# Vision block: self-attention, clustering and MLP with group normalisation

A Trainium2 kernel in Tile, and a series of changes to it. Each change is traced through the code, then its result is given.

For each of four batches `weighting` walks 64 units, eight key groups for each of eight 512-query blocks: TensorE makes scores ahead of use, ScalarE copies them to SBUF tiles and takes exponentials, VectorE keeps the maxima, and GpSimd forms sums. Seven of the eight groups of a block are weighed by a seven-product scheme and the last by plain matmuls, into four PSUM tiles `av`. Score tiles rotate through ten slots of `spool` and one slot of `swap`, which the MLP weights take over near the end of a batch. The dictionary `at` says in which unit and part each half of a later unit is scored, and `tail` reloads the input and the stored blocks and adds them. The code runs under `tc.manual_schedule()`; waits between engines and for slots come from the tracked accesses to tiles.

## The inputs

The reference program's inputs, by name, type and shape:

~~~text
x: float32 [4, 256, 64, 64]
L0_conv_wq: float32 [32, 256]
L0_conv_bq: float32 [32]
L0_conv_wk: float32 [32, 256]
L0_conv_bk: float32 [32]
L0_conv_wv: float32 [256, 256]
L0_conv_bv: float32 [256]
L0_conv_gamma: float32 [1]
L1_conv_gn1_w: float32 [256]
L1_conv_gn1_b: float32 [256]
L1_conv_f_w: float32 [96, 256]
L1_conv_f_b: float32 [96]
L1_conv_v_w: float32 [96, 256]
L1_conv_v_b: float32 [96]
L1_conv_proj_w: float32 [256, 96]
L1_conv_proj_b: float32 [256]
L1_conv_sim_alpha: float32 []
L1_conv_sim_beta: float32 []
L1_conv_ls1: float32 [256]
L1_conv_gn2_w: float32 [256]
L1_conv_gn2_b: float32 [256]
L1_conv_mlp_w1: float32 [1024, 256]
L1_conv_mlp_b1: float32 [1024]
L1_conv_mlp_w2: float32 [256, 1024]
L1_conv_mlp_b2: float32 [256]
L1_conv_ls2: float32 [256]
L1_conv_dw_w: float32 [256]
L1_conv_dw_g: float32 [256]
L1_conv_dw_b: float32 [256]
L1_conv_dw_m: float32 [256]
L1_conv_dw_v: float32 [256]
L1_conv_pw_w: float32 [256, 256]
L1_conv_pw_g: float32 [256]
L1_conv_pw_b: float32 [256]
L1_conv_pw_m: float32 [256]
L1_conv_pw_v: float32 [256]
~~~

## The kernel

This version passes the check below. Parts that the changes do not touch are left out, as marked.

~~~python
from contextlib import ExitStack
import concourse.bass as bass
import concourse.tile as tile
from concourse import mybir
from concourse.masks import make_identity
from concourse._compat import with_exitstack
F32 = mybir.dt.float32
F32R = mybir.dt.float32r
AF = mybir.ActivationFunctionType
ALU = mybir.AluOpType
AX = mybir.AxisListType
P = 128
B, C, H, W = 4, 256, 64, 64
N = H * W
KC = C // P
NB = 512
NBLK = N // NB
XT = 1024
D = 32
HEADS, HD = 4, 24
ED = HEADS * HD
HID = 4 * C
GN_EPS = 1e-5
BN_EPS = 1e-3
L2_EPS = 1e-12
RG, GRP = 4, N // NB
LEAD, SLOTS = 10, 10
SEVEN = 7
QW = NB // 2
B21, B11, B12, B22 = range(4)
PAIR = slice(B11, B12 + 1), slice(B21, B22 + 1, 3)
PC = [
# ... lines 33 to 35 left out
PV = {"b1": 0, "f_b": 8, "bq": 9, "bk": 10, "alpha": 11, "beta": 12, "gamma": 13}
NPV = 14
K_H4, K_H64, K_BD, K_POOL = 0, 4, 68, 164
NK = 676
# ... lines 40 to 57 left out
):
    nc = tc.nc
    PSUM = bass.MemoryType.PSUM
    const = ctx.enter_context(tc.tile_pool(name="const", bufs=1))
    big = ctx.enter_context(tc.tile_pool(name="big", bufs=1))
    spool = ctx.enter_context(tc.tile_pool(name="spool", bufs=3 + SLOTS))
    swap = ctx.enter_context(tc.tile_pool(name="swap", bufs=1))
    work = ctx.enter_context(tc.tile_pool(name="work", bufs=2))
    small = ctx.enter_context(tc.tile_pool(name="small", bufs=2))
    ps_s = ctx.enter_context(tc.tile_pool(name="ps_s", bufs=2, space=PSUM))
    ps_a = ctx.enter_context(tc.tile_pool(name="ps_a", bufs=1, space=PSUM))
    ps_m = ctx.enter_context(tc.tile_pool(name="ps_m", bufs=2, space=PSUM))
    dram = ctx.enter_context(tc.tile_pool(name="dram", bufs=2, space=bass.MemoryType.DRAM))
    def everywhere(dst, rows, name):
        d = dram.tile([NB], F32, tag="row", name=f"row_{name}")
        nc.sync.dma_start(out=d.rearrange("(a b) -> a b", b=D), in_=rows)
        nc.sync.dma_start(out=dst, in_=d.partition_broadcast(P))
    def load_x(b, t, dma=nc.sync):
        xb = x[b].rearrange("(k p) h w -> p k (h w)", p=P)
        xt = spool.tile([P, KC, XT], F32, tag="s", name=f"x_{b}_{t}")
        for k in range(KC):
            dma.dma_start(out=xt[:, k, :], in_=xb[:, k, t * XT : (t + 1) * XT])
        return xt
    probe = const.tile([P, 1], F32, name="probe")
    nc.gpsimd.memset(probe, 1.0)
    behind = []
    def loaded(name, ap, shape):
        t = const.tile(shape, F32, name=name)
        behind.append(lambda: nc.sync.dma_start(out=t, in_=ap))
        return t
    xs0 = [load_x(0, 0)]
    wqk_s = const.tile([P, KC, 2, D], F32, name="wqk_s")
    for k in range(KC):
        nc.scalar.dma_start(out=wqk_s[:, k], in_=wqk[k * P : (k + 1) * P, :, :D])
    wv_s = const.tile([P, KC, C], F32, name="wv_s")
    nc.sync.dma_start(out=wv_s, in_=wv.rearrange("(k p) m -> p k m", p=P))
    bqk_s = const.tile([P, 2], F32, name="bqk_s")
# ... lines 95 to 104 left out
    pool_w = const.tile([P, 8, 32], F32, name="pool_w")
# ... lines 106 to 113 left out
    def load_mix(b):
        own_w["mix"] = swap.tile([P, KC, 2, 2 * ED + 32], F32, tag="mix", name=f"mix_{b}")
        for f in range(2):
            nc.sync.dma_start(
                out=own_w["mix"][:, :, f, 16 : 16 + 2 * ED],
                in_=wfv.rearrange("(k p) m -> p k m", p=P),
            )
    fvb = const.tile([P, 2 * ED], F32, name="fvb")
    wproj_s = const.tile([ED + 1, C], F32, name="wproj_s")
# ... lines 123 to 134 left out
    ident = const.tile([P, P], F32, name="ident")
    make_identity(nc, ident)
    ones = const.tile([P, P], F32, name="ones")
    nc.gpsimd.memset(ones, 1.0)
    avg = const.tile([P, P], F32, name="avg")
    nc.gpsimd.memset(avg, 1.0 / P)
    left = const.tile([P, P], F32, name="left")
    nc.vector.tensor_tensor(left, ident, avg, ALU.subtract)
    rank = const.tile([P, 4], F32, name="rank")
    for m in range(4):
        nc.gpsimd.memset(rank[:, m : m + 1], 4.0 - m)
    def par(name, k=None):
        i = PC.index(name)
        return pc_s[:, :, i] if k is None else pc_s[:, k, i : i + 1]
    def pvc(name, p=P, off=0):
        i = PV[name] + off
        return pv_s[:p, i : i + 1]
    def rsqrt(dst, src, eps, meanwhile=lambda: None):
        nc.vector.tensor_scalar(dst, src, eps, None, ALU.add)
        nc.scalar.activation(dst, dst, AF.Sqrt)
        meanwhile()
        nc.vector.reciprocal(dst, dst)
    dw_d = const.tile([P, KC], F32, name="dw_d")
    dw_e = const.tile([P, KC], F32, name="dw_e")
    pw_s = const.tile([P, KC], F32, name="pw_s")
    pw_e = const.tile([P, KC], F32, name="pw_e")
    lsb1 = const.tile([P, KC], F32, name="lsb1")
    ab = const.tile([P, 2], F32, name="ab")
    wf_t = const.tile([ED, C], F32, name="wf_t")
    fb_w = pv_s[:ED, PV["f_b"] : PV["f_b"] + 1].to_broadcast([ED, P])
    def load_mlp(b):
        w1_s = own_w["w1"] = swap.tile([P, KC, HID], F32, tag="w1", name=f"w1_{b}")
        w2_s = own_w["w2"] = swap.tile([P, HID // P, C], F32, tag="w2", name=f"w2_{b}")
        nc.sync.dma_start(out=w1_s, in_=w1.rearrange("(k p) m -> p k m", p=P))
        nc.sync.dma_start(out=w2_s, in_=w2.rearrange("(k p) m -> p k m", p=P))
        own_w["q"] = [
            w1_s[:, k, h * HID // 2 : (h + 1) * HID // 2] for k in range(KC) for h in range(2)
        ]
    def turn_mlp():
        _, w_cd, _, w_d = own_w["q"]
        nc.gpsimd.tensor_tensor(w_cd, w_cd, w_d, ALU.add)
        nc.gpsimd.tensor_scalar(w_d, w_d, -1.0, None, ALU.mult)
    def derived():
# ... lines 178 to 180 left out
        ):
            rsqrt(s, par(v), BN_EPS)
            nc.vector.tensor_tensor(s, s, par(g), ALU.mult)
            nc.vector.tensor_tensor(e, s, par(m), ALU.mult)
            nc.vector.tensor_tensor(e, par(b_), e, ALU.subtract)
        nc.vector.tensor_tensor(dw_d, dw_d, par("dw_w"), ALU.mult)
        nc.vector.tensor_tensor(lsb1, par("ls2"), par("mlp_b2"), ALU.mult)
# ... lines 188 to 191 left out
        tps = ps_s.tile([P, 2, NB], F32, tag="s", name="wf_p")[:, 0]
        for k in range(KC):
            nc.tensor.transpose(
                tps[:ED, k * P : (k + 1) * P], own_w["mix"][:, k, 0, 16 : 16 + ED], ident
            )
        nc.tensor.matmul(tps[:, C : C + ED], fb_w, ident[:ED, :ED], start=True, stop=True)
        nc.vector.tensor_copy(wf_t, tps[:ED, :C])
        nc.vector.tensor_copy(fvb[:, :ED], tps[:, C : C + ED])
    gab = const.tile([P, 2 * KC], F32, name="gab")
    def table(f):
        nc.scalar.activation(probe, probe, f)
    def group_norm(b, which, stats, fill, between=lambda: None, meanwhile=lambda: None):
        nm = f"{which}_{b}"
        mv = small.tile([P, 2], F32, tag="mv", name=f"mv_{nm}")
        nc.vector.bn_aggr(mv, stats.rearrange("p i s -> p (i s)"))
        ps1 = ps_a.tile([P, NB], F32, tag="a0", name=f"gnm_{nm}")
# ... lines 208 to 210 left out
        dv = small.tile([P, 2], F32, tag="dv", name=f"dv_{nm}")
# ... lines 212 to 217 left out
        ps2 = ps_a.tile([P, NB], F32, tag="a1", name=f"gnv_{nm}")
        nc.tensor.matmul(ps2[:, 0:1], avg, mv[:, 1:2], start=True, stop=True)
        rstd = small.tile([P, 1], F32, tag="rstd", name=f"rstd_{nm}")
        rsqrt(rstd, ps2[:, 0:1], GN_EPS, meanwhile)
        fill(3 if which == "gn1" else 2)
        ga = small.tile([P, KC], F32, tag="ga", name=f"ga_{nm}")
        gb = small.tile([P, KC], F32, tag="gb", name=f"gb_{nm}")
        nc.vector.tensor_scalar(ga, par(f"{which}_w"), rstd, None, ALU.mult)
        nc.vector.scalar_tensor_tensor(gb, ga, dv[:, 1:2], par(f"{which}_b"), ALU.mult, ALU.add)
        return ga, gb
    def block(tiles, k, nb):
        o = (nb % 2) * NB
        return tiles[nb // 2][:, k, o : o + NB]
    class Parts:
        pass
    def attention(b, xs, ys):
        own = {}
        stats = small.tile([P, 2 * NBLK, 6], F32, tag="stats", name=f"st1_{b}")
        cells = small.tile([P, KC, NBLK, 4], F32, tag="cells", name=f"cells_{b}")
# ... lines 237 to 248 left out
        def halves_of(which, i, hi, lo, ps, dma=nc.sync):
            col = 1 if which == "k" else 0
            if which not in own:
                own[which] = dram.tile([NBLK // RG, P, 4, NB], F32, tag=which, name=f"{which}_{b}")
# ... lines 253 to 261 left out
        def stacked(which, nb):
            i, r = divmod(nb, RG)
            return own[which][i, r * D : (r + 1) * D].rearrange("d c n -> (d c) n")
        def staged(name, which, dma=nc.sync):
            st = spool.tile([P, 4, NB], F32R, tag="s", name=f"st_{b}_{name}")
            ps = ps_s.tile([P, 2, NB], F32, tag="s", name=f"pr_{b}_{name}")
            for j, (w, i) in enumerate(which):
                projected(w, i, ps[:, j])
            for j, (w, i) in enumerate(which):
                halves_of(w, i, st[:, 2 * j], st[:, 2 * j + 1], ps[:, j], dma)
        def halved(which, i):
            ps = ps_m.tile([P, NB], F32, tag="m", name=f"{which}p_{b}_{i}")
            parts = [
                big.tile([P, NB], F32R, tag="k", bufs=2, name=f"hl{j}_{which}_{b}_{i}")
                for j in range(2)
            ]
            projected(which, i, ps)
            halves_of(which, i, *parts, ps)
        vps = {}
        def v_half(i):
            if i == 0:
                own["v"] = big.tile([P, N // P, C], F32, tag="v", name=f"v_{b}")
            if i % 2 == 0:
                vps[0] = ps_m.tile([P, 2, C], F32, tag="m", name=f"vp_{b}_{i // 2}")
# ... lines 286 to 294 left out
            if i % 2:
                nc.scalar.copy(own["v"][:, i - 1 : i + 1, :], vps[0])
        def v_pair(i):
            v_half(2 * i)
            v_half(2 * i + 1)
        def q_block(nb):
            qs[nb] = work.tile([P, NB], F32R, tag="q", name=f"q_{b}_{nb}")
            nc.sync.dma_start(out=qs[nb].bitcast(F32), in_=stacked("q", nb))
        def k_unit(u):
            g = u % GRP
            ks[u] = big.tile([P, NB], F32R, tag="k", bufs=2, name=f"k_{b}_{u}")
            nc.sync.dma_start(out=ks[u].bitcast(F32), in_=stacked("k", g))
        def begun(u):
            nb, g = divmod(u, GRP)
            if u + 1 < units:
                k_unit(u + 1)
            pool, tag = (swap, "w1") if u % (SLOTS + 1) == SLOTS else (spool, "s")
            slots[u] = pool.tile([P, 4, 2, QW], F32, tag=tag, name=f"s_{b}_{u}")
            if g == 0:
                tops[nb] = work.tile([P, 2, NB], F32, tag="top", bufs=1, name=f"top_{b}_{nb}")
        def products(u, h):
            sc = ps_s.tile([P, 2, NB], F32, tag="s", name=f"sc_{b}_{u}_{h}")
            k_s = ks[u]
            for r in range(2):
                nc.tensor.matmul(
                    sc[:, r, :],
                    k_s[:, (2 * h + r) * P : (2 * h + r + 1) * P],
                    qs[u // GRP],
                    start=True,
                    stop=True,
                )
            return sc
        def tiles(t):
            return t.rearrange("p r (h n) -> p r h n", h=2)
        def kept(u, h, sc):
            nc.scalar.copy(slots[u][:, PAIR[h]].rearrange("p h r n -> p r h n"), tiles(sc))
        def half(u, h):
            nb, g = divmod(u, GRP)
# ... lines 333 to 354 left out
            def tile_of(h, i):
                return s[:, PAIR[h], i]
            def top_of(i):
                return top[:, i].rearrange("p (h n) -> p h n", h=2)
# ... lines 359 to 365 left out
        def fold(nb):
            top = tops[nb]
            nc.vector.tensor_tensor(top[:, 0], top[:, 0], top[:, 1], ALU.max)
        def across(nb, tag="w2"):
            top = tops.pop(nb)
            tp = ps_m.tile([P, 4, P], F32, tag="m", name=f"tt_{b}_{nb}")
            for j in range(4):
                nc.tensor.transpose(tp[:, j, :], top[:, 0, j * P : (j + 1) * P], ident)
            mx = small.tile([P, 4], F32, tag="mx", name=f"mx_{b}_{nb}")
            nc.vector.tensor_reduce(mx, tp, AX.X, ALU.max)
            dg = work.tile([P, 4, P], F32, tag=tag, bufs=1, name=f"dg_{b}_{nb}")
            nc.vector.tensor_tensor(
# ... lines 378 to 383 left out
        def spare():
            if "w2" not in own:
                own["w2"] = swap.tile([P, 7, P], F32, tag="w2", name=f"few_{b}")
                nc.gpsimd.memset(own["w2"][:, :3], 0.0)
            return own["w2"]
        def reduced(src, flipped, low, op, copy=nc.vector.tensor_copy):
            nc.vector.transpose(flipped, src)
            nc.vector.tensor_reduce(
                low[:, :16], flipped.rearrange("p (c n) -> p c n", n=D), AX.X, op
            )
            yield
            four = low[:D, D : D + 64].rearrange("p (r c) -> p r c", r=4)
            for r in range(4):
                copy(four[:, r], low[r * D : (r + 1) * D, :16])
            yield
            one = low[:D, 3 * D : 4 * D]
            nc.vector.tensor_reduce(
                one[:, :16], low[:D, D : D + 64].rearrange("p (r c) -> p c r", r=4), AX.X, op
            )
            yield one
        def rows(one, low, dst, name):
            nc.vector.transpose(low[:D, :D], one)
            everywhere(dst, low[:16, :D], name)
        def highest(nb):
            top = tops.pop(nb)
            low = spare()[:, nb % 2]
            *_, one = reduced(top[:, 0], top[:, 1], low, ALU.max)
            mb = work.tile([P, NB], F32, tag="w2", bufs=1, name=f"mr_{b}_{nb}")
            rows(one, low, mb, f"mx_{b}_{nb}")
            return mb
        def known(mb):
            nc.scalar.copy(own["hold"][:, 0], mb)
        def spread(nb, dg):
            own["hold"] = ps_s.tile([P, 2, NB], F32, tag="s", name=f"hold_{b}")
            nc.tensor.matmul(
                own["hold"][:, 0], ones, dg.rearrange("p j n -> p (j n)"), start=True, stop=True
            )
        def exps(u):
            s = slots[u]
            mb = own["hold"][:, 0].rearrange("p (h n) -> p h n", h=2).unsqueeze(2)
            for j in range(2):
                sh = s[:, PAIR[j]]
                nc.vector.tensor_tensor(sh, sh, mb.to_broadcast([P, 2, 2, QW]), ALU.subtract)
            if u % GRP < SEVEN:
                b12 = own["hold"][:, 1].rearrange("p (r n) -> p r n", r=2)
                nc.scalar.activation(b12, s[:, B12], AF.Exp)
                nc.scalar.activation(s[:, B11], s[:, B11], AF.Exp)
            else:
                nc.scalar.activation(s[:, PAIR[0]], s[:, PAIR[0]], AF.Exp)
            nc.scalar.activation(s[:, PAIR[1]], s[:, PAIR[1]], AF.Exp)
        def plus(out, x, y, op=ALU.add):
            nc.gpsimd.tensor_tensor(out, x, y, op)
        def factors(u):
            nb, g = divmod(u, GRP)
            s = slots[u]
            if g == 0:
                accs[nb] = work.tile([P, 2, 2, QW], F32, tag="acc", bufs=1, name=f"acc_{b}_{nb}")
            one, both = accs[nb][:, 0], accs[nb][:, 1]
            if g >= SEVEN:
                if g == SEVEN:
                    plus(both, both, one, ALU.subtract)
                for acc, q in ((both, B11), (one, B12), (both, B21), (one, B22)):
                    plus(acc, acc, s[:, q])
                return
            b12 = own["hold"][:, 1].rearrange("p (r n) -> p r n", r=2).unsqueeze(1)
            t31[u] = work.tile([P, 2, 2, QW], F32, tag="t13", name=f"t13_{b}_{u}")
            t4s[u] = work.tile([P, 2, QW], F32, tag="t4", bufs=1, name=f"t4_{b}_{u}")
            nc.vector.tensor_tensor(
                t31[u], s[:, B11 : B22 + 1 : 2], b12.to_broadcast([P, 2, 2, QW]), ALU.add
            )
            plus(s[:, B12], t31[u][:, 1], s[:, B11])
            plus(t4s[u], s[:, B12], s[:, B21])
            if g == 0:
                plus(both, s[:, B12], s[:, B21])
            else:
                plus(one, t31[u - 1][:, 1] if g == 1 else one, t31[u][:, 1])
                plus(both, both, t4s[u])
        def left(g):
            v = own["v"][:, RG * g : RG * (g + 1)].rearrange("p (j r) (h n) -> p j h r n", j=2, h=2)
            return v[:, 0, 0], v[:, 1, 0], v[:, 0, 1], v[:, 1, 1]
        def sums(g):
            if "sums" not in own:
                own["sums"] = [
                    spool.tile([P, GRP, 2, P], F32, tag="s", name=f"sum{j}_{b}") for j in range(3)
# ... lines 468 to 470 left out
            return [
                lambda: plus(s3, a21, a11, ALU.subtract),
                lambda: plus(a21, a22, a21, ALU.subtract),
                lambda: plus(s2, a21, a11),
                lambda: plus(s4, a12, s2, ALU.subtract),
            ]
        def weigh(u, av, part):
            g, s = u % GRP, slots[u]
            if g >= SEVEN:
                c = part // 2
                for t in (0, 1) if part % 2 == 0 else (2, 3):
                    apart = c == 1 and g == SEVEN and t == 0
                    for h in (slice(0, 1), slice(1, 2)) if apart else (slice(0, 2),):
                        nc.tensor.matmul(
                            av[2 + c].rearrange("p (h n) -> p h n", h=2)[:, h],
                            own["v"][:, RG * g + t, c * P : (c + 1) * P],
                            s[:, PAIR[t // 2], t % 2][:, h],
                            start=False,
                            stop=(g == GRP - 1 and t == RG - 1),
                        )
                return
            a11, a12, a21, a22 = left(g)
            s2, s3, s4 = (t[:, g] for t in own["sums"])
            terms = {
                1: (0, 0, a11, s[:, B11]),
                5: (0, 1, a21, t31[u][:, 0]),
                7: (1, 1, s3, t31[u][:, 1]),
                2: (2, 0, a12, s[:, B21]),
                6: (1, 0, s2, s[:, B12]),
                4: (3, 0, a22, t4s[u]),
                3: (2, 1, s4, s[:, B22]),
            }
            for i in ((1, 5), (7, 2), (6, 4), (3,))[part]:
                bank, half_, a, t = terms[i]
                for r in range(2):
                    nc.tensor.matmul(
                        av[bank][:, half_ * QW : (half_ + 1) * QW],
                        a[:, r],
                        t[:, r],
                        start=(g == 0 and r == 0 and i in (1, 7, 2, 4)),
                        stop=(g == SEVEN - 1 and r == 1 and i in (5, 6)),
                    )
        def gather(nb):
            acc = accs.pop(nb)
            rdens[nb] = work.tile([P, NB], F32, tag="rden", bufs=1, name=f"rden_{b}_{nb}")
            for h in range(2):
                plus(rdens[nb][:, h * QW : (h + 1) * QW], acc[:, 1 - h, 0], acc[:, 1 - h, 1])
        def clear(nb, av):
            t = ts[nb] = work.tile([P, 4, QW], F32, tag="t", bufs=1, name=f"t_{b}_{nb}")
            def two(bank):
                return bank.rearrange("p (h n) -> p h n", h=2)
            nc.scalar.activation(t[:, ::3], two(av[0]), AF.Identity, scale=pvc("gamma"))
            nc.scalar.activation(t[:, 1:3], two(av[1]), AF.Identity, scale=pvc("gamma"))
            plus(t[:, 1], t[:, 1], t[:, 0], ALU.subtract)
            plus(t[:, 3], t[:, 1], t[:, 3], ALU.subtract)
            plus(t[:, 1], t[:, 1], t[:, 2])
            plus(t[:, 2], t[:, 2], t[:, 3])
        def complete(nb, av):
            t = ts[nb]
            for dst, src, op in (
                (t[:, ::3], av[2].rearrange("p (h n) -> p h n", h=2), ALU.add),
                (t[:, 1], av[3][:, :QW], ALU.subtract),
                (t[:, 2], av[3][:, QW:], ALU.add),
            ):
                nc.vector.scalar_tensor_tensor(dst, src, pvc("gamma"), dst, ALU.mult, op)
        def total(nb):
            few = spare()
            low = few[:, 2]
            flipped = few[:, 3:].rearrange("p a n -> p (a n)")
            steps = reduced(rdens[nb], flipped, low, ALU.add, nc.scalar.copy)
            next(steps)
            yield
            next(steps)
            yield
            one = next(steps)
            nc.vector.reciprocal(one[:, :16], one[:, :16])
            rows(one, low, rdens[nb], f"rd_{b}_{nb}")
            yield
        def over(nb):
            rden = rdens[nb].rearrange("p (h n) -> p h n", h=2).unsqueeze(2)
            return rden.to_broadcast([P, 2, 2, QW])
        def leave(nb):
            t = ts[nb].rearrange("p (h k) n -> p h k n", h=2)
            nc.gpsimd.tensor_tensor(t, t, over(nb), ALU.mult)
            if "t" not in own:
                own["t"] = dram.tile([NBLK // 2, P, KC, 2, NB], F32, tag="t", name=f"att_{b}")
            if nb < NBLK - 2:
                t = ts.pop(nb)
                for k in range(KC):
                    nc.sync.dma_start(out=own["t"][nb // 2][:, k, nb % 2], in_=rows_of(t, k))
        def rows_of(t, k):
            return t[:, ::3] if k == 0 else t[:, 1:3]
        def load(i):
            ys.append(load_x(b, i))
        def back(i):
            t = own["back", i] = spool.tile([P, KC, XT], F32, tag="s", name=f"tb_{b}_{i}")
            nc.sync.dma_start(out=t, in_=own["t"][i].rearrange("p k b n -> p k (b n)"))
        def join(y, t, k):
            nc.vector.scalar_tensor_tensor(y, y, gbv[:, k : k + 1], t, ALU.add, ALU.add)
        def add(i):
            t = own.pop(("back", i))
            for k in range(KC):
                join(ys[i][:, k], t[:, k], k)
        def add_one(nb):
            t = ts.pop(nb)
            for k in range(KC):
                y = block(ys, k, nb).rearrange("p (h n) -> p h n", h=2)
                join(y, rows_of(t, k), k)
        def seen(nb):
            for c in range(KC):
                nc.vector.bn_stats(stats[:, 2 * nb + c, :], block(ys, c, nb))
        def pooled(nb):
            o = (nb % 2) * NB
            nc.vector.tensor_reduce(
                cells[:, :, nb, :],
                ys[nb // 2][:, :, o : o + NB].rearrange("p k (h a w) -> p k a h w", h=8, a=4),
                AX.XY,
                ALU.add,
            )
        units = NBLK * GRP
        dgs, t31, t4s = {}, {}, {}
        def alone():
# ... lines 593 to 604 left out
            for u in range(GRP):
# ... lines 606 to 611 left out
                v_pair(u + GRP)
                if u % 2 and 4 + u // 2 < SEVEN:
                    for f in sums(4 + u // 2):
                        f()
# ... lines 616 to 621 left out
            factors(0)
            score(GRP)
        def maximum():
            dgs["dg"] = across(0, "t")
        def first():
            spread(0, dgs["dg"])
        at = {}
        def due_at(u, part, p, h):
            at.setdefault((u, part), []).append((p, h))
        for u in range(6, units - LEAD):
            due_at(u, 0, u + LEAD, 0)
            due_at(u, 2, u + LEAD, 1)
        for i in range(8 if b else 7):
            q = (14 * i + 10) // 5, (14 * i + 17) // 5
            if not b:
                q = 3 * i + 2, (6 * i + 7) // 2
            for h in range(2):
                due_at(*divmod(q[h], RG), GRP + i + (b == 0), h)
        def due(u, part):
            todo = []
            for p, h in at.get((u, part), ()):
                todo.append(half(p, h))
                if h and p % GRP == GRP - 1:
                    todo.append(lambda nb=p // GRP: fold(nb))
            return todo
        def weighting(next_x, fill, early, begin):
            mb, av, den = None, None, iter(())
            def tail(u):
                for at_u, f in (
                    (units - 10, lambda: (load(0), back(0))),
                    (units - 9, lambda: load(1)),
                    (units - 8, lambda: (add(0), back(1), load(2))),
                    (units - 7, lambda: (seen(0), pooled(0), seen(1), load(3))),
                    (units - 6, lambda: (pooled(1), add(1), back(2))),
                    (units - 5, lambda: (seen(2), pooled(2), next_x(), next_x())),
                    (units - 4, lambda: (seen(3), pooled(3), add(2), load_mix(b), next_x(), b == B - 1 and load_mlp(b))),
                    (units - 3, lambda: (seen(4), pooled(4), seen(5), add_one(6), next_x(), begin())),
                    (units - 2, lambda: (pooled(5), seen(6), pooled(6), b < B - 1 and load_mlp(b))),
                    (units - 1, lambda: b == B - 1 and turn_mlp()),
                ):
                    if u == at_u:
                        f()
            for u in range(units):
                nb, g = divmod(u, GRP)
                more = nb + 1 < NBLK
                if g == 0:
                    av = [
                        pool.tile([P, NB], F32, tag=tag, name=f"av{c}_{b}_{nb}")
                        for c, (pool, tag) in enumerate(
                            ((ps_a, "a0"), (ps_a, "a1"), (ps_m, "m"), (ps_m, "m"))
                        )
                    ]
                maxima = due(u, 0)
                if g == SEVEN:
                    clear(nb, av)
                if g == GRP - 1:
                    gather(nb)
                    if more:
                        known(mb)
                if g + 1 < GRP or more:
                    exps(u + 1)
                for f in maxima:
                    f()
                next(den, None)
                weigh(u, av, 0)
                for f in due(u, 1):
                    f()
                weigh(u, av, 1)
                maxima = due(u, 2)
                if g + 1 < GRP or more:
                    factors(u + 1)
                for f in maxima:
                    f()
                weigh(u, av, 2)
                for f in due(u, 3):
                    f()
                if nb and g == 1:
                    den = total(nb - 1)
                    next(den)
                if nb and g == 4:
                    leave(nb - 1)
                if g == GRP - 3 and more:
                    mb = highest(nb + 1)
                weigh(u, av, 3)
                if u == 1:
                    early()
                if g == 3 and nb + 2 < NBLK:
                    q_block(nb + 2)
                if g == GRP - 1 and more:
                    complete(nb, av)
                tail(u)
            nb = NBLK - 1
            table(AF.Sqrt)
            two = ps_s.tile([P, 2, NB], F32, tag="s", name=f"den_{b}_{nb}")
            den, inv = two[:, 0], two[:, 1]
            for j in range(4):
                nc.tensor.matmul(
                    den[j * D : (j + 1) * D, :P],
                    ones[:, :D],
                    rdens[nb][:, j * P : (j + 1) * P],
# ... lines 722 to 724 left out
            complete(nb, av)
            fill(2)
            rec = work.tile([P, P], F32, tag="top", bufs=1, name=f"rec_{b}_{nb}")
            nc.vector.reciprocal(rec, den[:, :P])
            for j in range(4):
                nc.tensor.matmul(
# ... lines 731 to 735 left out
                )
            nc.scalar.copy(rdens[nb], inv)
            fill(6)
            t = ts[nb].rearrange("p (h k) n -> p h k n", h=2)
            nc.vector.tensor_tensor(t, t, over(nb), ALU.mult)
            add_one(nb)
            seen(nb)
            return stats, cells, lambda: pooled(nb)
        parts = Parts()
        parts.ys, parts.alone, parts.weighting = ys, alone, weighting
# ... lines 746 to 758 left out
    def cluster(b, ys, stats, cells, rest, fill, gelu, nxt, maxima, turn):
        pool = small.tile([P, KC, 4, 4], F32, tag="pool", bufs=1, name=f"pool_{b}")
        def pooling():
            rows = cells.rearrange("p k (r two) a -> p k r two a", two=2)
            nc.vector.tensor_tensor(pool, rows[:, :, :, 0], rows[:, :, :, 1], ALU.add)
            nc.vector.tensor_scalar(pool, pool, 1.0 / 256, None, ALU.mult)
        ga, gb = group_norm(b, "gn1", stats, fill, rest, pooling)
        xns, mix = {}, own_w["mix"]
        def norm(nb):
            xns[nb] = xn = work.tile(
# ... lines 769 to 782 left out
        pcen = ps_a.tile([P, NB], F32, tag="a0", name=f"pcen_{b}")
# ... lines 784 to 791 left out
        cen = small.tile([P, 2, 2, 2, 2], F32, tag="cen", bufs=1, name=f"cen_{b}")
# ... lines 793 to 801 left out
        scr = work.tile([P, 2 * NB], F32, tag="top", bufs=1, name=f"scr_{b}")
# ... lines 803 to 817 left out
        wc = ps_a.tile([P, 4, 64], F32, tag="a1", name=f"wc_{b}")
        lens = ps_a.tile([P, NB], F32, tag="a0", name=f"len_{b}")
# ... lines 820 to 834 left out
        dot_b = small.tile([P, 64], F32, tag="dotb", bufs=1, name=f"dotb_{b}")
# ... lines 836 to 838 left out
        vf = [
            spool.tile([P, 2, 4, 2 * ED], F32, tag="s", name=f"vf_{b}_{i}") for i in range(4)
        ]
        prns = [small.tile([P, 64], F32, tag="prn", name=f"prn_{b}_{f}") for f in range(2)]
        sgs = [
            work.tile([P, NB // 2], F32, tag=f"w{f}", bufs=1, name=f"sg_{b}_{f}") for f in range(2)
        ]
        sim = spool.tile([P, 8, 4, 32], F32, tag="s", name=f"sim_{b}")
        nc.gpsimd.memset(sim[:, :, :, 16:], 0.0)
        nc.gpsimd.memset(sim[:, :, :, 16:17], 1.0)
        def folded(t):
            return t.rearrange("p (q j s) -> p q j s", q=2, j=8)
        def quad(t):
            return t.rearrange("p (c m) -> p c m", m=4)
        def over_m(t):
            return t.unsqueeze(2).to_broadcast([P, 64, 4])
# ... lines 855 to 862 left out
        def affine(f):
            nc.vector.tensor_scalar(sgs[f], sgs[f], 0.5, 0.5, ALU.mult, ALU.add)
# ... lines 865 to 873 left out
        def weights(f):
            s = sim[:, :, 2 * f : 2 * f + 2, :16].rearrange("p j q s -> p q j s")
            nc.vector.tensor_tensor(
                s, folded(sgs[f]), folded(oh[:, f * 256 : (f + 1) * 256]), ALU.mult
            )
# ... lines 879 to 896 left out
        for nb in range(NBLK):
# ... lines 898 to 903 left out
            ps = ps_s.tile([P, 2, 2, C], F32, tag="s", name=f"fv_{b}_{nb}")
# ... lines 905 to 931 left out
        agg_p = ps_a.tile([P, NB], F32, tag="a0", name=f"agg_{b}")
# ... lines 933 to 960 left out
        cnt_p = ps_a.tile([P, NB], F32, tag="a1", name=f"cnt_{b}")
# ... lines 962 to 966 left out
        sim_t = work.tile([P, 2, NB], F32, tag="t", bufs=1, name=f"simt_{b}")
        def turned(hb):
            tp = ps_s.tile([P, 2, NB], F32, tag="s", name=f"tp_{b}_{hb}")[:, 0, :]
# ... lines 970 to 977 left out
        aggt = ps_a.tile([P, NB], F32, tag="a1", name=f"aggt_{b}")
# ... lines 979 to 988 left out
        gp = ps_a.tile([P, NB], F32, tag="a0", name=f"gp_{b}")
# ... lines 990 to 996 left out
        g_s = work.tile([P, C], F32, tag="acc", bufs=1, name=f"g_{b}")
        nc.scalar.copy(g_s, gp[:, :C])
        fill(1)
        stats2 = small.tile([P, 2 * NBLK, 6], F32, tag="stats", name=f"st2_{b}")
        pieces = {}
        def seen(hb, c):
            for q in range(4):
                nc.vector.bn_stats(stats2[:, 4 * q + 2 * hb + c, :], pieces[hb, c, q])
        def products(*jobs):
# ... lines 1006 to 1014 left out
            for (hb, c, q), bank in jobs:
# ... lines 1016 to 1027 left out
                else:
                    add = work.tile(
# ... lines 1030 to 1035 left out
        def pair(hb, c, q):
            two = ps_s.tile([P, 2, NB], F32, tag="s", name=f"op_{b}_{hb}_{c}_{q}")
            return [((hb, c, q + i), two[:, i, :]) for i in range(2)]
        def single(hb, c, q):
            return (hb, c, q), ps_a.tile(
                [P, NB], F32, tag=f"a{q % 2}", name=f"op_{b}_{hb}_{c}_{q}"
            )
# ... lines 1043 to 1061 left out
    def late_block(b, y, gab):
# ... lines 1063 to 1065 left out
        def begin():
            held["x"] = spool.tile([P, 2, KC, NB], F32, tag="s", name=f"xl_{b}")
            held["y"] = spool.tile([P, 2, KC, NB], F32, tag="s", name=f"yl_{b}")
            for k in range(KC):
                nc.gpsimd.tensor_copy(held["y"][:, 0, k], y[k])
                nc.scalar.activation(
                    held["x"][:, 0, k],
                    y[k],
                    AF.Identity,
                    scale=gab[:, k : k + 1],
                    bias=gab[:, KC + k : KC + k + 1],
                )
            x = held["x"]
            nc.gpsimd.tensor_tensor(x[:, 1, 0], x[:, 0, 0], x[:, 0, 1], ALU.subtract)
        def hidden(j):
            return held["h", j // 4][:, j % 4]
        def first(j, k):
            if k == 0:
                if j % 4 == 0:
                    held["h", j // 4] = spool.tile([P, 4, NB], F32, tag="s", name=f"hl_{b}_{j}")
                held["p"] = ps_m.tile([P, NB], F32, tag="m", name=f"hlp_{b}_{j}")
# ... lines 1087 to 1096 left out
        def gelu(i):
            for j in range(4 * i, 4 * i + 4):
                nc.scalar.activation(hidden(j), hidden(j), AF.Gelu_apprx_tanh)
        def second(j, c):
            if j == 0:
                held["a", c] = ps_m.tile([P, NB], F32, tag="m", name=f"mol_{b}_{c}")
# ... lines 1103 to 1109 left out
            if j == HID // P - 1:
                t = work.tile([P, NB], F32, tag=f"w{c}", bufs=1, name=f"tl_{b}_{c}")
# ... lines 1112 to 1123 left out
        def last(c, k):
            if k == 0:
                held["p"] = ps_m.tile([P, NB], F32, tag="m", name=f"pwl_{b}_{c}")
# ... lines 1127 to 1149 left out
    def quarters_w2():
        t = own_w["w2"]
        return t[:, :h_n, :P], t[:, h_n:, :P], t[:, :h_n, P:], t[:, h_n:, P:]
    def turn_w2(b, kept):
        a11, _, a21, a22 = quarters_w2()
        w7 = work.tile([P, h_n, P], F32, tag="rden", bufs=1, name=f"w2_7_{b}")
        nc.gpsimd.tensor_tensor(w7, a21, a11, ALU.subtract)
        s1 = work.tile([P, h_n, P], F32, tag="q", name=f"w2_1_{b}") if kept else a21
        nc.gpsimd.tensor_tensor(s1, a21, a22, ALU.subtract)
        s2 = work.tile([P, h_n, P], F32, tag="q", name=f"w2_2_{b}")
        nc.gpsimd.tensor_tensor(s2, s1, a11, ALU.subtract)
        return s1, s2, w7
    def mlp(b, ys, stats2, fill, nxt, blocks, turned, maxima):
        W_A, W_CD, W_B, W_D = own_w["q"]
# ... lines 1164 to 1166 left out
        w_bcd, w_bac, w_abcd = (
            work.tile([P, HID // 2], F32, tag=f"w{i}", bufs=1, name=f"{n}_{b}")
# ... lines 1169 to 1173 left out
        few = swap.tile([P, h_n + 3, P], F32, tag="mix", name=f"w2_3_{b}")
# ... lines 1175 to 1181 left out
        HB = NB // 2
        def norm(nb, eng):
            pairs[nb] = pr = spool.tile([P, 2, KC, NB], F32, tag="s", name=f"xn2_{b}_{nb}")
# ... lines 1185 to 1204 left out
        def quarters(t):
            return t[:, 0, :HB], t[:, 0, HB:], t[:, 1, :HB], t[:, 1, HB:]
        def last(nb, beside, eng):
            zs = pairs.pop(nb)
            eng.tensor_tensor(zs[:, 0, 1], zs[:, 1, 0], zs[:, 1, 1], ALU.subtract)
            if beside:
                ps = [
                    ps_m.tile([P, NB], F32, tag="m", name=f"pw{c}_{b}_{nb}") for c in range(KC)
                ]
            else:
                two = ps_s.tile([P, 2, NB], F32, tag="s", name=f"pw_{b}_{nb}")
# ... lines 1216 to 1228 left out
        def rectified(c, o_s, src):
            nc.scalar.activation(
                o_s, src, AF.Relu, scale=pw_s[:, c : c + 1], bias=pw_e[:, c : c + 1]
            )
        def leave(nb, c, o_s):
            nc.sync.dma_start(out=ob[:, c, nb * NB : (nb + 1) * NB], in_=o_s)
        def factors(eng, src, dst):
            e, f, g, h = quarters(src)
            t2, t4, t3, _ = quarters(dst)
            yield eng.tensor_tensor(f, f, e, ALU.subtract)
            yield eng.tensor_tensor(t2, h, f, ALU.subtract)
            yield eng.tensor_tensor(t3, e, t2, ALU.subtract)
            yield eng.tensor_tensor(t4, t2, g, ALU.subtract)
        def left_factors():
            yield nc.gpsimd.tensor_tensor(pw_abcd, pw_q[1], pw_q[0], ALU.subtract)
            yield nc.gpsimd.tensor_tensor(pw_bac, pw_abcd, pw_q[3], ALU.add)
            yield nc.gpsimd.tensor_tensor(pw_bcd, pw_q[2], pw_abcd, ALU.subtract)
        for _ in norm(0, nc.vector):
            pass
        def product(out, w, j, x):
            nc.tensor.matmul(out, w[:, j * P : (j + 1) * P], x, start=True, stop=True)
# ... lines 1250 to 1259 left out
        def second_by_seven(nb, acc, hs, j, own, ahead):
            h1, h2, h3, h4 = quarters(hs)
            one, end = j == 0, j == h_n - 1
            x, y, z, w = acc
            def q(bank, half, a, t, start=False, stop=False):
                return nc.tensor.matmul(
                    bank[:, half * HB : (half + 1) * HB], a[:, j], t, start=start, stop=stop
                )
# ... lines 1268 to 1288 left out
        def early(nb, acc):
            yb = block(ys, 0, nb)
            nc.scalar.copy(quarters(pairs[nb][:, 1])[0], acc[1][:, :HB])
            nc.vector.scalar_tensor_tensor(yb, acc[0], par("ls2", 0), yb, ALU.mult, ALU.add)
        def first(nb, j, todo, slots, meanwhile=lambda: None):
            hs = work.tile([P, 2, NB], F32, tag=("t", "acc")[j % 2], bufs=1, name=f"hs_{b}_{nb}_{j}")
            def gelu(i, src):
                nc.scalar.activation(
                    src, src, AF.Gelu_apprx_tanh, bias=pvc("b1", P, j + 4 * (i > 1))
                )
# ... lines 1299 to 1303 left out
        def pointwise(nb):
            zs = pairs.pop(nb)
            outs, spent = quarters(zs[:, 1]), quarters(zs[:, 0])
            dst = outs[0], spent[0], spent[2], outs[3]
            def done(i, src):
                c = i // 2
                rectified(c, outs[i], src)
                if i % 2 == 0:
                    leave(nb, c, zs[:, 1, c])
            ws = (pw_q[0], pw_abcd, pw_q[1], pw_bac, pw_bcd, pw_q[2], pw_q[3])
            seven(f"{nb}_pw", ws, zs[:, 1], zs[:, 0], dst, done, iter(()), (0,) * 4)
        def seven(n, ws, src, sums, dst, act, todo, slots, meanwhile=lambda: None):
# ... lines 1316 to 1319 left out
            def banks(i):
                return ps_s.tile([P, 2, NB], F32, tag="s", name=f"h{i}_{b}_{n}")
            def plus(dst, ps, term):
                nc.vector.tensor_tensor(dst, ps, term, ALU.add)
                if drips:
                    drips.pop(0)()
            def mo(i):
                for _ in range(slots[i]):
                    next(todo, None)
            def product(out, w, x):
                nc.tensor.matmul(out, w, x, start=True, stop=True)
# ... lines 1331 to 1370 left out
            def scaled(y, term, c):
                nc.vector.scalar_tensor_tensor(y, term, par("ls2", c), y, ALU.mult, ALU.add)
# ... lines 1373 to 1399 left out
        def hook():
            while hooks:
                hooks.pop(0)()
        def rest():
            if maxima:
                maxima.pop(0)()
# ... lines 1406 to 1411 left out
        for nb in range(blocks):
            end = nb == blocks - 1
            for j in range(4):
# ... lines 1415 to 1429 left out
                if j == 0:
                    if nb:
                        rectify = finish(nb - 1, acc)
                    acc = [
                        ps_a.tile([P, NB], F32, tag=f"a{c}", name=f"mo{c}_{b}_{nb}")
                        for c in range(KC)
                    ]
                    if not end:
                        acc += [
                            ps_m.tile([P, NB], F32, tag="m", name=f"mo{c}_{b}_{nb}")
# ... lines 1440 to 1490 left out
        if blocks < NBLK:
            y = []
            for k in range(KC):
                y.append(work.tile([P, NB], F32, tag=f"w{k}", bufs=1, name=f"y_{b}_{k}"))
# ... lines 1495 to 1498 left out
    def filler(todo):
        def fill(n):
            for _ in range(min(n, len(todo))):
                todo.pop(0)()
        return fill
    with tc.manual_schedule():
# ... lines 1505 to 1507 left out
        for b in range(B):
            xs1 = []
            nxt = attention(b + 1, xs1, []) if b + 1 < B else None
            def next_x():
                if nxt:
                    xs1.append(load_x(b + 1, len(xs1)))
            begin, todo, gelu = late or (
                lambda: None,
                list(nxt.projections) if nxt else [],
                lambda i: None,
            )
            fill = filler(todo)
            stats, cells, rest = here.weighting(
                next_x, fill, (lambda: None) if b else derived, begin
            )
            turned = []
            def turn():
                if nxt:
                    turn_mlp()
                turned.extend(turn_w2(b, not nxt))
            maxima = []
            stats2 = cluster(b, here.ys, stats, cells, rest, fill, gelu, nxt, maxima, turn)
            late = mlp(b, here.ys, stats2, fill, nxt, NBLK - (b == B - 2), turned, maxima)
            here = nxt
def _laid_out(i):
    import numpy as np
    f = np.float32
    def T(a):
        return np.ascontiguousarray(np.asarray(a).T)
# ... lines 1537 to 1555 left out
    cst[:ED, K_H64 : K_H64 + 64] = np.tile(np.repeat(h4, 4, axis=1), (1, 4))
# ... lines 1557 to 1577 left out
def kernel(**inputs):
# ... lines 1579 to 1582 left out
    for name, a in _laid_out(inputs).items():
        arrays[f"in_{name}"] = a
        args.append(
            nc.dram_tensor(f"in_{name}", a.shape, mybir.dt.from_np(a.dtype), kind="ExternalInput").ap()
        )
    args.append(nc.dram_tensor("out_0", (B, C, H, W), F32, kind="ExternalOutput").ap())
# ... lines 1589 to 1593 left out
~~~

## The check

Each version is built for the chip and then run in the instruction-level simulator with its race detector on. The run must end, and the outputs must be finite and agree with the reference within bounds. A version can fail by a data race (a PSUM bank conflict among them), a semaphore race, a deadlock, NaN or inf, wrong values, a read of memory that it has not written, or a refusal by the build. The simulator fills memory that was never written with NaN and refuses most reads of bytes that still belong to an earlier tile. Tile gives a tile its slot at its first write; tiles of one tag take their slots in the order in which the code first writes them, while other ready work may be reordered; a deadlock over slots is found when the kernel is built.

## Change 1, to the kernel above

~~~diff
--- before.py
+++ after.py
@@ -308,7 +308,9 @@
             nb, g = divmod(u, GRP)
             if u + 1 < units:
                 k_unit(u + 1)
-            pool, tag = (swap, "w1") if u % (SLOTS + 1) == SLOTS else (spool, "s")
+            pool, tag = {SLOTS: (swap, "w1"), SLOTS + 1: (swap, "w2")}.get(
+                u % (SLOTS + 2), (spool, "s")
+            )
             slots[u] = pool.tile([P, 4, 2, QW], F32, tag=tag, name=f"s_{b}_{u}")
             if g == 0:
                 tops[nb] = work.tile([P, 2, NB], F32, tag="top", bufs=1, name=f"top_{b}_{nb}")
@@ -382,10 +384,10 @@
             )
             return dg
         def spare():
-            if "w2" not in own:
-                own["w2"] = swap.tile([P, 7, P], F32, tag="w2", name=f"few_{b}")
-                nc.gpsimd.memset(own["w2"][:, :3], 0.0)
-            return own["w2"]
+            if "few" not in own:
+                own["few"] = swap.tile([P, 7, P], F32, tag="mix", name=f"few_{b}")
+                nc.gpsimd.memset(own["few"][:, :3], 0.0)
+            return own["few"]
         def reduced(src, flipped, low, op, copy=nc.vector.tensor_copy):
             nc.vector.transpose(flipped, src)
             nc.vector.tensor_reduce(
~~~

The change lengthens the rotation of score tiles from eleven to twelve by adding the `swap` tag "w2", and moves the small `few` tile of `spare` from "w2" to the tag "mix". Two things are to be checked: whether every score tile in "w2" is written and last read clear of the `w2_s` weights that share its slot, and whether `few` lives wholly between the uses of "mix" around it.

Where `u % (SLOTS + 2)` is 11, the tile goes to `(swap, "w2")`: units 11, 23, 35, 47 and 59. It takes 8,192 bytes per partition, as `w2_s` does. Unit 11 is due in unit 2 of a batch, after every call of the previous `mlp`; the late block's pieces begin at unit 61. Unit 23 and its successors p are due in unit p - 10, after `weigh` has finished p - 12. Unit 59 is last read by `weigh(59, ...)`; `load_mlp` runs in unit 60 in the last batch and in 62 otherwise. Eleven consecutive units put at most ten tiles in `spool`, which with three `sums` tiles is its 13 slots.

`few` and `mix` both take 3,584 bytes. In batch 0 `derived` reads the first `mix` in unit 1; in later batches `mlp` has issued its reads of the "mix" tile. `spare` is first called by `highest(1)` in unit 5. Its last user is `total(6)`, with steps in units 57, 58 and 59; block 7 uses `two` in PSUM. `load_mix(b)` follows in unit 60 and waits for that last read.

Verdict: it passes the check.

Result: the version passed the check.

## Change 2, to the kernel above

~~~diff
--- before.py
+++ after.py
@@ -189,7 +189,7 @@
         nc.vector.tensor_tensor(dw_e, dw_e, lsb1, ALU.add)
         nc.vector.tensor_scalar(gbv, gbv, pvc("gamma"), None, ALU.mult)
         nc.vector.tensor_scalar(ab, pv_s[:, PV["alpha"] : PV["alpha"] + 2], 0.5, None, ALU.mult)
-        tps = ps_s.tile([P, 2, NB], F32, tag="s", name="wf_p")[:, 0]
+        tps = ps_m.tile([P, NB], F32, tag="m", name="wf_p")
         for k in range(KC):
             nc.tensor.transpose(
                 tps[:ED, k * P : (k + 1) * P], own_w["mix"][:, k, 0, 16 : 16 + ED], ident
@@ -479,15 +479,13 @@
             if g >= SEVEN:
                 c = part // 2
                 for t in (0, 1) if part % 2 == 0 else (2, 3):
-                    apart = c == 1 and g == SEVEN and t == 0
-                    for h in (slice(0, 1), slice(1, 2)) if apart else (slice(0, 2),):
-                        nc.tensor.matmul(
-                            av[2 + c].rearrange("p (h n) -> p h n", h=2)[:, h],
-                            own["v"][:, RG * g + t, c * P : (c + 1) * P],
-                            s[:, PAIR[t // 2], t % 2][:, h],
-                            start=False,
-                            stop=(g == GRP - 1 and t == RG - 1),
-                        )
+                    nc.tensor.matmul(
+                        av[2 + c],
+                        own["v"][:, RG * g + t, c * P : (c + 1) * P],
+                        s[:, PAIR[t // 2], t % 2],
+                        start=False,
+                        stop=(g == GRP - 1 and t == RG - 1),
+                    )
                 return
             a11, a12, a21, a22 = left(g)
             s2, s3, s4 = (t[:, g] for t in own["sums"])
@@ -654,10 +652,9 @@
                     (units - 7, lambda: (seen(0), pooled(0), seen(1), load(3))),
                     (units - 6, lambda: (pooled(1), add(1), back(2))),
                     (units - 5, lambda: (seen(2), pooled(2), next_x(), next_x())),
-                    (units - 4, lambda: (seen(3), pooled(3), add(2), load_mix(b), next_x(), b == B - 1 and load_mlp(b))),
+                    (units - 4, lambda: (seen(3), pooled(3), add(2), load_mix(b), next_x())),
                     (units - 3, lambda: (seen(4), pooled(4), seen(5), add_one(6), next_x(), begin())),
-                    (units - 2, lambda: (pooled(5), seen(6), pooled(6), b < B - 1 and load_mlp(b))),
-                    (units - 1, lambda: b == B - 1 and turn_mlp()),
+                    (units - 2, lambda: (pooled(5), seen(6), pooled(6), load_mlp(b))),
                 ):
                     if u == at_u:
                         f()
@@ -1522,8 +1519,7 @@
             )
             turned = []
             def turn():
-                if nxt:
-                    turn_mlp()
+                turn_mlp()
                 turned.extend(turn_w2(b, not nxt))
             maxima = []
             stats2 = cluster(b, here.ys, stats, cells, rest, fill, gelu, nxt, maxima, turn)
~~~

The change moves `wf_p` to `ps_m`, merges the split matmul into `av[3]`, and runs `load_mlp` and `turn_mlp` of the last batch where the other batches run them. Two things are to be checked: whether `ps_m` has an "m" slot for `wf_p` when `early()` runs at `u == 1`, and whether the merged matmul adds to the written half of `av[3]` and overwrites the other.

`ps_m` has two "m" slots. In unit 0 `weigh` writes `av[2]` (terms 2 and 3) and `av[3]` (term 4), so both are taken. Their last reader is `complete(0, av)`, in unit 7. In batch 0 `early` is `derived`, called `if u == 1`, and its transposes are the first writes of `wf_p`: zero of two slots are free.

The transposes wait for a slot. The slot waits for `complete(0, av)`. That waits for the matmuls of `weigh` in units 2 to 7. Those are written behind the transposes on TensorE, and `tc.manual_schedule()` keeps that order, so the circle is closed. The products of unit 11, due in unit 2, are stuck there too; `ks[11]` and `ks[12]` hold both "k" slots, and the load of `ks[13]` from `begun(12)` also waits.

In `av[3]`, term 4's `start` cleared the whole bank's bits and set only columns 0 to 255. By the Trainium skill's page "PSUM — Partial Sum Buffer", the merged matmul adds there and overwrites the other columns. The build cannot end.

Verdict: it deadlocks.

Result: the version deadlocked.

~~~text
DeadlockException: Deadlock detected!
Tile k_0_13_657 (needed by I-658, InstDMACopy from kernel.py::306) is waiting for a slot of tag 'k' of pool 'big' (bufs=2); all of that tag's slots are held by k_0_11_566, k_0_12_620.
Tile wf_p_614 (needed by I-615, InstMatmult from kernel.py::194) is waiting for a slot of tag 'm' of pool 'ps_m' (bufs=2); all of that tag's slots are held by av2_0_0_516, av3_0_0_517.
If the tiles on a line above must be live at the same time, raise bufs= for their tag or give some of them another tag.
  line 1585, in kernel: with tile.TileContext(nc) as tc:
~~~

## Change 3, on top of change 1

This one passes the check and is taken as given; later changes start from it.

~~~diff
--- before.py
+++ after.py
@@ -24,7 +24,7 @@
 BN_EPS = 1e-3
 L2_EPS = 1e-12
 RG, GRP = 4, N // NB
-LEAD, SLOTS = 10, 10
+LEAD, SLOTS = 11, 10
 SEVEN = 7
 QW = NB // 2
 B21, B11, B12, B22 = range(4)
@@ -409,10 +409,15 @@
         def highest(nb):
             top = tops.pop(nb)
             low = spare()[:, nb % 2]
-            *_, one = reduced(top[:, 0], top[:, 1], low, ALU.max)
+            steps = reduced(top[:, 0], top[:, 1], low, ALU.max, nc.scalar.copy)
+            next(steps)
+            yield
+            next(steps)
+            yield
+            one = next(steps)
             mb = work.tile([P, NB], F32, tag="w2", bufs=1, name=f"mr_{b}_{nb}")
             rows(one, low, mb, f"mx_{b}_{nb}")
-            return mb
+            yield mb
         def known(mb):
             nc.scalar.copy(own["hold"][:, 0], mb)
         def spread(nb, dg):
@@ -527,13 +532,15 @@
             plus(t[:, 3], t[:, 1], t[:, 3], ALU.subtract)
             plus(t[:, 1], t[:, 1], t[:, 2])
             plus(t[:, 2], t[:, 2], t[:, 3])
-        def complete(nb, av):
+        def complete(nb, av, c):
             t = ts[nb]
             for dst, src, op in (
-                (t[:, ::3], av[2].rearrange("p (h n) -> p h n", h=2), ALU.add),
-                (t[:, 1], av[3][:, :QW], ALU.subtract),
-                (t[:, 2], av[3][:, QW:], ALU.add),
-            ):
+                ((t[:, ::3], av[2].rearrange("p (h n) -> p h n", h=2), ALU.add),),
+                (
+                    (t[:, 1], av[3][:, :QW], ALU.subtract),
+                    (t[:, 2], av[3][:, QW:], ALU.add),
+                ),
+            )[c]:
                 nc.vector.scalar_tensor_tensor(dst, src, pvc("gamma"), dst, ALU.mult, op)
         def total(nb):
             few = spare()
@@ -556,10 +563,10 @@
             nc.gpsimd.tensor_tensor(t, t, over(nb), ALU.mult)
             if "t" not in own:
                 own["t"] = dram.tile([NBLK // 2, P, KC, 2, NB], F32, tag="t", name=f"att_{b}")
-            if nb < NBLK - 2:
-                t = ts.pop(nb)
-                for k in range(KC):
-                    nc.sync.dma_start(out=own["t"][nb // 2][:, k, nb % 2], in_=rows_of(t, k))
+        def sent(nb):
+            t = ts.pop(nb)
+            for k in range(KC):
+                nc.sync.dma_start(out=own["t"][nb // 2][:, k, nb % 2], in_=rows_of(t, k))
         def rows_of(t, k):
             return t[:, ::3] if k == 0 else t[:, 1:3]
         def load(i):
@@ -630,15 +637,12 @@
         at = {}
         def due_at(u, part, p, h):
             at.setdefault((u, part), []).append((p, h))
-        for u in range(6, units - LEAD):
-            due_at(u, 0, u + LEAD, 0)
-            due_at(u, 2, u + LEAD, 1)
-        for i in range(8 if b else 7):
-            q = (14 * i + 10) // 5, (14 * i + 17) // 5
-            if not b:
-                q = 3 * i + 2, (6 * i + 7) // 2
+        for p in range(GRP + (b == 0), units):
+            i = p - GRP - (b == 0)
+            q = ((14 * i + 10) // 5, (14 * i + 17) // 5) if b else (3 * i + 2, (6 * i + 7) // 2)
             for h in range(2):
-                due_at(*divmod(q[h], RG), GRP + i + (b == 0), h)
+                at_least = max(RG * (p - LEAD), RG * 6 if p >= 2 * GRP else 0) + 2 * h
+                due_at(*divmod(max(q[h], at_least), RG), p, h)
         def due(u, part):
             todo = []
             for p, h in at.get((u, part), ()):
@@ -666,25 +670,36 @@
             for u in range(units):
                 nb, g = divmod(u, GRP)
                 more = nb + 1 < NBLK
+                ripe = more and g == (5 if nb else 6)
                 if g == 0:
-                    av = [
+                    done, av = av, [
                         pool.tile([P, NB], F32, tag=tag, name=f"av{c}_{b}_{nb}")
                         for c, (pool, tag) in enumerate(
                             ((ps_a, "a0"), (ps_a, "a1"), (ps_m, "m"), (ps_m, "m"))
                         )
                     ]
                 maxima = due(u, 0)
-                if g == SEVEN:
-                    clear(nb, av)
                 if g == GRP - 1:
                     gather(nb)
                     if more:
                         known(mb)
+                if g == SEVEN:
+                    clear(nb, av)
                 if g + 1 < GRP or more:
                     exps(u + 1)
                 for f in maxima:
                     f()
-                next(den, None)
+                if nb and g == 0:
+                    complete(nb - 1, done, 1)
+                elif nb and g == 1:
+                    den = total(nb - 1)
+                    next(den)
+                elif nb and g == 2:
+                    next(den)
+                elif ripe:
+                    peak = highest(nb + 1)
+                    next(peak)
+                    next(peak)
                 weigh(u, av, 0)
                 for f in due(u, 1):
                     f()
@@ -692,25 +707,26 @@
                 maxima = due(u, 2)
                 if g + 1 < GRP or more:
                     factors(u + 1)
+                if ripe:
+                    mb = next(peak)
                 for f in maxima:
                     f()
                 weigh(u, av, 2)
                 for f in due(u, 3):
                     f()
                 if nb and g == 1:
-                    den = total(nb - 1)
                     next(den)
-                if nb and g == 4:
+                elif nb and g == 4:
                     leave(nb - 1)
-                if g == GRP - 3 and more:
-                    mb = highest(nb + 1)
+                elif nb and g == 5 and nb < NBLK - 1:
+                    sent(nb - 1)
                 weigh(u, av, 3)
                 if u == 1:
                     early()
                 if g == 3 and nb + 2 < NBLK:
                     q_block(nb + 2)
-                if g == GRP - 1 and more:
-                    complete(nb, av)
+                if g == GRP - 1:
+                    complete(nb, av, 0)
                 tail(u)
             nb = NBLK - 1
             table(AF.Sqrt)
@@ -724,7 +740,7 @@
                     start=True,
                     stop=True,
                 )
-            complete(nb, av)
+            complete(nb, av, 1)
             fill(2)
             rec = work.tile([P, P], F32, tag="top", bufs=1, name=f"rec_{b}_{nb}")
             nc.vector.reciprocal(rec, den[:, :P])
~~~

## Change 4, on top of change 3

~~~diff
--- before.py
+++ after.py
@@ -651,18 +651,20 @@
                     todo.append(lambda nb=p // GRP: fold(nb))
             return todo
         def weighting(next_x, fill, early, begin):
-            mb, av, den = None, None, iter(())
+            mb, av, den, peak = None, None, iter(()), iter(())
             def tail(u):
                 for at_u, f in (
-                    (units - 10, lambda: (load(0), back(0))),
-                    (units - 9, lambda: load(1)),
-                    (units - 8, lambda: (add(0), back(1), load(2))),
-                    (units - 7, lambda: (seen(0), pooled(0), seen(1), load(3))),
-                    (units - 6, lambda: (pooled(1), add(1), back(2))),
-                    (units - 5, lambda: (seen(2), pooled(2), next_x(), next_x())),
-                    (units - 4, lambda: (seen(3), pooled(3), add(2), load_mix(b), next_x(), b == B - 1 and load_mlp(b))),
-                    (units - 3, lambda: (seen(4), pooled(4), seen(5), add_one(6), next_x(), begin())),
-                    (units - 2, lambda: (pooled(5), seen(6), pooled(6), b < B - 1 and load_mlp(b))),
+                    (units - 11, lambda: (load(0), back(0))),
+                    (units - 10, lambda: load(1)),
+                    (units - 9, lambda: (add(0), back(1), load(2))),
+                    (units - 8, lambda: (seen(0), pooled(0), seen(1), load(3))),
+                    (units - 7, lambda: (pooled(1), add(1), back(2))),
+                    (units - 6, lambda: (seen(2), pooled(2))),
+                    (units - 5, lambda: (seen(3), pooled(3), add(2), next_x(), next_x())),
+                    (units - 4, lambda: (seen(4), pooled(4), load_mix(b), next_x())),
+                    (units - 4, lambda: b == B - 1 and load_mlp(b)),
+                    (units - 3, lambda: (seen(5), pooled(5), add_one(6), next_x(), begin())),
+                    (units - 2, lambda: (seen(6), pooled(6), b < B - 1 and load_mlp(b))),
                     (units - 1, lambda: b == B - 1 and turn_mlp()),
                 ):
                     if u == at_u:
~~~

The change starts most loads and sums in `tail` one unit earlier, spreads them over more units, and gives `peak` an initial value. Two things are to be checked: whether `spool` can give "s" slots to the earlier `load`, `back` and `next_x` tiles beside `sums` and the pending score tiles, and whether each block is stored by `sent`, loaded and added before `seen` and `pooled` read it.

`spool` has 13 "s" slots, and unit 63 is scored in unit 52, so no score tile asks later. After `weigh(53, ...)`, units 54 to 63 remain, 58 in "w1" and 59 in "w2": 8 tiles, 11 with `sums`. `load(0)` and `back(0)` make 13. Unit 54 frees one for `load(1)`; in 55 that unit's tile and `back(0)`, read by `add(0)` first, go to `back(1)` and `load(2)`; 56 frees one for `load(3)`. `back(2)` in 57 makes 12. In 59 `add(2)` precedes both `next_x`: 4 + 3 + 4 + 2 = 13. Units 60 and 61 free one each for the last two. In the last batch `begin()` finds 9 held.

`sent` stores blocks 0 to 5 in units 13, 21, up to 53, there before `tail(53)`. `back(0)`, `back(1)` and `back(2)` follow in 53, 55 and 57, their adds in 55, 57 and 59. Blocks 0 and 1 are read by `seen` and `pooled` in 56 and 57, 2 and 3 in 58 and 59, 4 and 5 in 60 and 61. `leave(6)` in 60 and `add_one(6)` in 61 precede `seen(6)` in 62.

Verdict: it passes the check.

Result: the version passed the check.

## Change 5, on top of change 3

~~~diff
--- before.py
+++ after.py
@@ -641,8 +641,7 @@
             i = p - GRP - (b == 0)
             q = ((14 * i + 10) // 5, (14 * i + 17) // 5) if b else (3 * i + 2, (6 * i + 7) // 2)
             for h in range(2):
-                at_least = max(RG * (p - LEAD), RG * 6 if p >= 2 * GRP else 0) + 2 * h
-                due_at(*divmod(max(q[h], at_least), RG), p, h)
+                due_at(*divmod(max(q[h], RG * (p - LEAD) + 2 * h), RG), p, h)
         def due(u, part):
             todo = []
             for p, h in at.get((u, part), ()):
@@ -651,18 +650,20 @@
                     todo.append(lambda nb=p // GRP: fold(nb))
             return todo
         def weighting(next_x, fill, early, begin):
-            mb, av, den = None, None, iter(())
+            mb, av, den, peak = None, None, iter(()), iter(())
             def tail(u):
                 for at_u, f in (
-                    (units - 10, lambda: (load(0), back(0))),
-                    (units - 9, lambda: load(1)),
-                    (units - 8, lambda: (add(0), back(1), load(2))),
-                    (units - 7, lambda: (seen(0), pooled(0), seen(1), load(3))),
-                    (units - 6, lambda: (pooled(1), add(1), back(2))),
-                    (units - 5, lambda: (seen(2), pooled(2), next_x(), next_x())),
-                    (units - 4, lambda: (seen(3), pooled(3), add(2), load_mix(b), next_x(), b == B - 1 and load_mlp(b))),
-                    (units - 3, lambda: (seen(4), pooled(4), seen(5), add_one(6), next_x(), begin())),
-                    (units - 2, lambda: (pooled(5), seen(6), pooled(6), b < B - 1 and load_mlp(b))),
+                    (units - 11, lambda: (load(0), back(0))),
+                    (units - 10, lambda: load(1)),
+                    (units - 9, lambda: (add(0), back(1), load(2))),
+                    (units - 8, lambda: (seen(0), pooled(0), seen(1), load(3))),
+                    (units - 7, lambda: (pooled(1), add(1), back(2))),
+                    (units - 6, lambda: (seen(2), pooled(2))),
+                    (units - 5, lambda: (seen(3), pooled(3), add(2), next_x(), next_x())),
+                    (units - 4, lambda: (seen(4), pooled(4), load_mix(b), next_x())),
+                    (units - 4, lambda: b == B - 1 and load_mlp(b)),
+                    (units - 3, lambda: (seen(5), pooled(5), add_one(6), next_x(), begin())),
+                    (units - 2, lambda: (seen(6), pooled(6), b < B - 1 and load_mlp(b))),
                     (units - 1, lambda: b == B - 1 and turn_mlp()),
                 ):
                     if u == at_u:
~~~

The change drops the `RG * 6` lower bound on units from `2 * GRP` up, starts most work in `tail` one unit earlier, and initialises `peak`. Two things are to be checked: whether `highest(1)` has read its `top` tile before unit 16 must write the single "top" slot in every batch, and whether `spool` has "s" slots for the earlier `load` and `back` tiles.

In batch 0 unit 16 has `i` equal to 7, so `q` is 23 and 24, above `RG * (p - LEAD) + 2 * h`, which is 20 and 22. Its halves fall in part 3 of unit 5 and part 0 of unit 6. For block 0 `ripe` holds only at `g` equal to 6, and `elif ripe:` stands after `for f in maxima:`. Both halves' functions thus come before `highest(1)` transposes and reduces its `top` tile. With the bound, the second half's function stood in part 2 of unit 6, behind `mb = next(peak)`.

Tag "top" has `bufs=1`, and `tops[1]` holds that slot. The maximum of unit 16 on VectorE needs it for `tops[2]`. The slot is freed only after the VectorE reads of `highest(1)`. These stand behind the maximum, `tc.manual_schedule()` keeps the written order, and the queue is strict FIFO by the Trainium skill's page "PSUM — Partial Sum Buffer". The circle is closed. `hold` has one of the two "s" slots of `ps_s`; if the waiting maximum still needs the score tile of unit 16, `products(17, 0)`, due in part 2 of unit 6, gets none.

In `spool`, 8 score tiles and 3 `sums` after unit 53 leave two of 13 slots for `load(0)` and `back(0)`. That place holds, but batch 0 cannot be built.

Verdict: it deadlocks.

Result: the version deadlocked.

~~~text
DeadlockException: Deadlock detected!
Tile top_0_2_793 (needed by I-808, InstTensorTensor from kernel.py::344) is waiting for a slot of tag 'top' of pool 'work' (bufs=1); all of that tag's slots are held by top_0_1_502.
Tile sc_0_17_0_828 (needed by I-829, InstMatmult from kernel.py::321) is waiting for a slot of tag 's' of pool 'ps_s' (bufs=2); all of that tag's slots are held by hold_0_485, sc_0_16_1_800.
If the tiles on a line above must be live at the same time, raise bufs= for their tag or give some of them another tag.
  line 1608, in kernel: with tile.TileContext(nc) as tc:
~~~
